# A change to a kernel

A Trainium2 kernel in raw Bass. Each change is traced through the code before it is run; then its result is given, and at the end why.

## The inputs

From the reference program:

~~~python
kernel_name = 'mk_gnn_resnorm_d4_gnn_r32_4f6c92'
~~~

The reference program's inputs, by name, type and shape:

~~~text
x: float32 [50000, 128]
src: int32 [25000]
dst: int32 [25000]
edge_attr_64: float32 [25000, 64]
L0_gnn_W1: float32 [128, 64]
L0_gnn_al1: float32 [4, 16]
L0_gnn_ar1: float32 [4, 16]
L0_gnn_b1: float32 [64]
L0_gnn_W2: float32 [64, 128]
L0_gnn_al2: float32 [1, 128]
L0_gnn_ar2: float32 [1, 128]
L0_gnn_b2: float32 [128]
L1_gnn_W: float32 [128, 128]
L1_gnn_b: float32 [128]
L2_gnn_W1: float32 [192, 128]
L2_gnn_b1: float32 [128]
L2_gnn_W2: float32 [128, 128]
L2_gnn_b2: float32 [128]
L2_gnn_Wm: float32 [128, 128]
L2_gnn_bm: float32 [128]
L2_gnn_Wx: float32 [128, 128]
L2_gnn_bx: float32 [128]
L2_gnn_Ws: float32 [128, 128]
L2_gnn_bs: float32 [128]
L3_gnn_W: float32 [128, 128]
L3_gnn_att: float32 [1, 256]
L3_gnn_bias: float32 [128]
~~~

## The kernel

This version passes the check below. Parts that the changes do not touch are left out, as marked.

~~~python
from contextlib import ExitStack
import concourse.bass as bass
from concourse import mybir
F32 = mybir.dt.float32
BF16 = mybir.dt.bfloat16
F16 = mybir.dt.float16
I32 = mybir.dt.int32
U32 = mybir.dt.uint32
U8 = mybir.dt.uint8
ALU = mybir.AluOpType
ACT = mybir.ActivationFunctionType
X = mybir.AxisListType.X
P = 128
N, E, F = 50000, 25000, 128
HEADS, HID = 4, 16
HF = HEADS * HID
FW = HF + HEADS
XW = FW + 3
PW = XW + HEADS
HW = HF + 2
EF = 64
GT = 4
GE = GT * P
NG = -(-E // GE)
NT = NG * GT
CH = 2 * P
HI = -(-N // P)
NQ = NT * P // CH
EP = NT * P
GA = (NG + 1) // 2
GB = NG - GA
TA, EA = GA * GT, GA * GE
QA = EA // CH
RING = 4
BODIES = NG // RING
NJ = N // P
NTAIL = N - NJ * P
NQD = 2 * NG
NC = NQD * GT
CN = 5
# ... lines 41 to 43 left out
NR = (NT * FW + 2 * GE) // GE
# ... lines 45 to 49 left out
assert NG % RING == 1 and NQ * 2 == NT and NJ == (NQD - 1) * GT + 2
def program(nc, x, src, dst, ea, W1, al1, ar1, b1, W2, al2, ar2, b2, L1W, L1b,
            M1, m1, M2, m2, Mm, bm, Mx, bx, Ms, bs, W3, att, b4, out):
    def dram(name, shape, dt=F32):
        return nc.dram_tensor(name, shape, dt, kind="Internal").ap()
# ... lines 55 to 70 stand in the diff
        def sb(name, shape, dt=F32):
            return ctx.enter_context(nc.sbuf_tensor(name, shape, dt))
        def sem(name):
            return ctx.enter_context(nc.semaphore(name))
        bank = [ctx.enter_context(nc.psum_tensor(f"bank{n}", [P, 512], F32)) for n in range(8)]
        ident = sb("ident", [P, P])
# ... lines 77 to 79 left out
        W2_s = sb("W2_s", [HF + 1, F])
        W2x = sb("W2x", [HF, HF + 2])
# ... lines 82 to 101 left out
        hrow = sb("hrow", [P, HW])
        iota = sb("iota", [P, HI], F16)
        pcol = sb("pcol", [P, 1])
        hpad = sb("hpad", [P, 1])
        dlo = sb("dlo", [P, NT])
        dhi = sb("dhi", [P, NT])
        shi = sb("shi", [P, NT])
# ... lines 109 to 114 stand in the diff
        cv = sb("cv", [P, 10, CH])
        first = sb("first", [P, CH])
        last = sb("last", [P, CH])
        contb = sb("contb", [P, 2, CH], U8)
        keepf = sb("keepf", [P, CH])
# ... lines 120 to 122 left out
        head = sb("head", [P, CH])
# ... lines 124 to 126 left out
        linkf = sb("linkf", [P, NQ])
        linkb = sb("linkb", [P, NQ])
        linkfp = sb("linkfp", [P, NQ])
        linkbp = sb("linkbp", [P, NQ])
        endd = sb("endd", [P, 2])
        cont = sb("cont", [P, EP], U8)
        idx = sb("idx", [P, 4, NT + 8], I32)
        SRC, DST, FIRST, HID = range(4)
        X1I, X3I = DST, HID
        lastR = sb("lastR", [P, NT])
        invR = sb("invR", [P, NT])
        big = sb("big", [P, NT * FW + 2 * GE])
        feat = big[:, 0:NT * FW].rearrange("p (t f) -> p t f", f=FW)
        def part(start, n):
            return big[:, start * GE:start * GE + n]
# ... lines 142 to 151 left out
        xload = sb("xload", [P, 2, GT, F])
        xloadf = xload[:, :, :, :].rearrange("p r t f -> p r (t f)")
        ring = sb("ring", [P, RING, 2, GT, F])
# ... lines 155 to 164 left out
        before, after, raw, tmpw = zz[:, 0:NQ], zz[:, NQ:2 * NQ], zz[:, 2 * P:3 * P], zz[:, 3 * P:4 * P]
# ... lines 166 to 182 left out
        est = sb("est", [P, NT, 2])
        ecov = sb("ecov", [P, NT, CN])
        alpha3, found = dlo[:, :], dhi
# ... lines 186 to 191 left out
        logit, own = feat[:, :, HF:HF + 1], feat[:, :, HF + 1]
        alpha = sb("alpha", [P, NT, HEADS])
        logit4, own4 = alpha[:, :, 1:2], alpha[:, :, 2]
        carry = sb("carry", [P, 4, HEADS])
        R1 = G
        bnd = hidt[:, 0:1].bitcast(I32)
        bndf = hidt[:, 1:2]
        spare = ring[:, 3, 1, :, :].rearrange("p t f -> p (t f)")
        W2d, crow, cB = spare[:, 0:2 * HW], spare[0:HEADS, 2 * HW:2 * HW + P], spare[:, 400:401]
# ... lines 201 to 206 stand in the diff
        ohlo = [xloadf.rearrange("p r e -> p (r e)").bitcast(BF16)[:, n * GE:(n + 1) * GE].rearrange("p (c n) -> p c n", n=P)
                for n in range(4)]
# ... lines 209 to 217 left out
        cvf = cv[:, :, :].rearrange("p n c -> p (n c)")
        etemps = [cvf[:, n * NT:(n + 1) * NT] for n in range(4)]
        ntemps = [cvf[:, 4 * NT + n * NC:4 * NT + (n + 1) * NC] for n in range(4)]
# ... lines 221 to 225 left out
        rload = ring[:, :, 1]
# ... lines 227 to 235 left out
        def S(name):
            return sem_of(shared(name)[0])
        SHARED = {
# ... lines 239 to 245 stand in the diff
            "mm": (1, {"a": 1, "b": 1, "d": 1, "e": 1, "h": 1}),
            "z": (1, {"c": 1, "d": 1, "e": 1, "f": 1, "h": 1}),
# ... lines 248 to 281 left out
        def need(eng, name, n, per=1):
            if n > 0:
                wait(eng, name, n * per)
# ... lines 285 to 304 left out
        def slot_done(eng, name, i, j, per, lag=0):
            n = i + 1 - lag
            if isinstance(n, int) and n <= 0:
                return
            wait(eng, f"{name}{j}", n * per)
        class Chain:
# ... lines 311 to 313 left out
            def do(self, ins):
                ins.then_inc(S("dve_chain"), 1)
                Chain.done += 1
                return ins
            def hold(self):
                self.eng.wait_ge(S("dve_chain"), Chain.done)
            def link(self, ins):
                self.do(ins)
                self.hold()
        def four(g):
            return bass.ds(g * GT, GT)
# ... lines 325 to 358 left out
        def prep_loads(eng, half):
            eng.wait_ge(S("pads"), 1)
            for to, frm in (edges[:4], edges[4:])[half]:
                eng.dma_start(to, frm).then_inc(S("edges"), 16)
            if half:
                for n, frm in ((SRC, src), (DST, dst)):
                    eng.dma_start(idx[:, n, GT:GT + RING * GT], frm[0:RING * GE].rearrange("(c p) -> p c", p=P),
                                  allow_slow_non_contiguous=True).then_inc(S("idx0"), 16)
            for to, frm in loads[half::2]:
                eng.dma_start(to, frm).then_inc(S("weights"), 16)
        def prep_sync(sp):
            prep_loads(sp, 0)
            sp.wait_ge(S("srclo"), 1)
            sp.dma_start(srclo_d.rearrange("(q c) -> q c", c=CH), srclo[0:NQ, :]).then_inc(S("srclo_out"), 16)
            sp.wait_ge(S("cont_made"), 2)
            sp.dma_start(cont_d[0, :].rearrange("(q c) -> q c", c=CH), contb[0:NQ, 0, :]).then_inc(S("cont_out"), 16)
            sp.dma_start(cont_d[1, :].rearrange("(q c) -> q c", c=CH), contb[0:NQ, 1, :]) \
                .then_inc(S("cont_out"), 16)
            sp.wait_ge(S("cont_out"), 32)
            for n in range(2):
                k = (EA, EP - EA)[n]
                sp.dma_start(cont[n * HF:(n + 1) * HF, 0:k], cont_d[0, n * EA:n * EA + k].partition_broadcast(HF)) \
                    .then_inc(S("cont_in"), 16)
            sp.wait_ge(S("srclo_out"), 16)
            sp.wait_ge(S("hrow"), 1)
# ... lines 384 to 389 stand in the diff
            nc.gpsimd.iota(iota_i[:], [[1, HI]], base=0, channel_multiplier=0).then_inc(S("iotas"), 1)
# ... lines 391 to 396 stand in the diff
            nc.gpsimd.memset(after, 1.0).then_inc(made, 1)
            pool.wait_ge(made, 4)
            nc.gpsimd.affine_select(out=tri, in_=tri, compare_op=ALU.is_ge, fill=0.0, base=0,
                                    pattern=[[1, P]], channel_multiplier=-1).then_inc(made, 1)
            nc.gpsimd.affine_select(out=ident[:], in_=ident[:], compare_op=ALU.not_equal, fill=1.0, base=0,
                                    pattern=[[-1, P]], channel_multiplier=1).then_inc(made, 1)
            nc.gpsimd.affine_select(out=before, in_=before, compare_op=ALU.is_gt, fill=0.0, base=0,
                                    pattern=[[1, NQ]], channel_multiplier=-1).then_inc(made, 1)
            nc.gpsimd.affine_select(out=after, in_=after, compare_op=ALU.is_gt, fill=0.0, base=0,
                                    pattern=[[-1, NQ]], channel_multiplier=1).then_inc(made, 1)
        def prep_tensor(pe):
            pe.wait_ge(S("shapes"), 8)
            pe.wait_ge(S("prep_dve"), PREP_DVE["ends"])
            nc.tensor.transpose(bank[5][0:NQ, 0:NQ], cv[0:NQ, 1, 0:1].to_broadcast([NQ, NQ]), ident[0:NQ, 0:NQ])
            nc.tensor.transpose(bank[5][0:NQ, P:P + NQ], cv[0:NQ, 1, CH - 1:CH].to_broadcast([NQ, NQ]),
                                ident[0:NQ, 0:NQ]).then_inc(S("prep_pe"), 1)
            pe.wait_ge(S("prep_dve"), PREP_DVE["links"])
            nc.tensor.matmul(bank[6][0:NQ, 0:1], linkf[0:NQ, :], cv[0:NQ, 6, CH - 1:CH], start=True, stop=True)
            nc.tensor.matmul(bank[6][0:NQ, 1:2], linkb[0:NQ, :], cv[0:NQ, 7, 0:1],
                             start=True, stop=True).then_inc(S("prep_pe"), 1)
            pe.wait_ge(S("prep_dve"), PREP_DVE["tomake"])
            for m in range(5):
                if m % 2 == 0 and m:
                    pe.wait_ge(S("torow"), m)
                for r in range(2):
                    ins = nc.tensor.transpose(bank[m % 2][:, r * P:r * P + NQ],
                                              rowsrc[m][0:NQ, r * P:(r + 1) * P], ident[0:NQ, 0:NQ])
                ins.then_inc(S("rowps"), 1)
            pe.wait_ge(S("torow"), 5)
            pe.wait_ge(S("weights"), 16 * LOADS)
            nc.tensor.transpose(bank[0][:, 0:P], raw, ident[:])
            nc.tensor.transpose(bank[0][:, P:2 * P], W3_s[:], ident[:]).then_inc(S("prep_pe"), 1)
            pe.wait_ge(S("prep_dve"), PREP_DVE["biasc"])
            for n in range(4):
                ins = nc.tensor.transpose(bank[1][:, n * P:(n + 1) * P], biasc[:, n, :], ident[:])
            ins.then_inc(S("prep_pe"), 1)
            nc.tensor.transpose(bank[7][:, 0:P], bias[:, 2, :], ident[:]).then_inc(S("prep_pe"), 1)
# ... lines 434 to 442 left out
            nc.tensor.matmul(bank[4][:, 0:HW], hcol, W2x[:, 0:HW], start=True, stop=True).then_inc(S("prep_pe"), 1)
        rowsrc = [cv[:, 0, :], cv[:, 2, :], cv[:, 4, :], last, cv[:, 5, :]]
        raw4 = [msg[:, 0, n, :] for n in range(4)]
        def prep_vector(v):
            c = Chain(v)
            for t in (e_src, e_dst, e_prev, e_next):
                c.do(v.memset(t[:], 0 if t is e_src else N))
            c.hold()
# ... lines 451 to 457 stand in the diff
            c.do(v.tensor_copy(rc1[:], rc_i[:]))
            for t in (cross, ecov):
# ... lines 460 to 463 left out
            for n, t in ((0, e_src), (1, e_dst), (8, e_prev), (9, e_next)):
                c.do(v.tensor_copy(cv[:, n, :], t[:]))
            c.do(v.tensor_scalar(lo_i[:], e_src[:], P - 1, None, ALU.bitwise_and))
            c.hold()
            v.tensor_copy(srclo, lo_i[:]).then_inc(S("srclo"), 1)
            q = slice(0, NQ)
            v.sem_inc(S("prep_dve"), 1)
            c.do(v.tensor_tensor(first[:], cv[:, 1, :], cv[:, 8, :], ALU.not_equal))
            c.do(v.tensor_tensor(last[:], cv[:, 1, :], cv[:, 9, :], ALU.not_equal))
            v.tensor_tensor(contb[:, 0, :], cv[:, 1, :], cv[:, 8, :], ALU.is_equal).then_inc(S("cont_made"), 1)
            v.tensor_tensor(contb[:, 1, :], cv[:, 1, ::-1], cv[:, 9, ::-1], ALU.is_equal).then_inc(S("cont_made"), 1)
            c.hold()
            c.do(v.tensor_scalar(keepf[:], first[:], -1.0, 1.0, ALU.mult, ALU.add))
            c.do(v.tensor_scalar(keepb[:], last[:], -1.0, 1.0, ALU.mult, ALU.add))
            c.hold()
            c.do(v.memset(keepf[:, 0:1], 0.0))
            c.do(v.memset(keepb[:, CH - 1:CH], 0.0))
            c.do(v.tensor_scalar(head[:], cv[:, 1, :], cv[:, 1, 0:1], None, ALU.is_equal))
            c.do(v.tensor_scalar(tail[:], cv[:, 1, :], cv[:, 1, CH - 1:CH], None, ALU.is_equal))
            c.hold()
# ... lines 484 to 508 left out
            for m in range(5):
                v.wait_ge(S("rowps"), m + 1)
                to = idx[:, m, GT:GT + NT] if m < 3 else (lastR if m == 3 else invR)[:, :]
                q0 = RING * GT // 2 if m < 2 else 0
                to = to.rearrange("p (q r) -> p r q", r=2)[:, :, q0:]
                v.tensor_copy(to, bank[m % 2][:, 0:2 * P].rearrange("p (r q) -> p r q", r=2)[:, :, q0:NQ]) \
                    .then_inc(S("torow"), 1)
            v.wait_ge(S("torow"), 5)
# ... lines 517 to 539 left out
            c.hold()
# ... lines 541 to 547 left out
            c.hold()
# ... lines 549 to 557 left out
            c.do(v.tensor_scalar(b1c[:, 2:3], b1c[:, 0:1], 0.0, None, ALU.max))
            v.wait_ge(S("b1exp"), 1)
            c.hold()
# ... lines 561 to 567 stand in the diff
                c.do(v.tensor_scalar(cols_i[n], idx[:, kind, GT:GT + NT], by, None, op))
            c.hold()
            for to, frm in ((dlo, cols_i[0]), (dhi, cols_i[1]), (shi, cols_i[2])):
                c.do(v.tensor_copy(to[:], frm))
            c.do(v.tensor_scalar(hpad[:], pcol[:], float(EP + 1), None, ALU.add))
            c.hold()
# ... lines 574 to 580 left out
        def gather(pool, to, table, kind, g, done):
            for c in range(GT):
                nc.gpsimd.indirect_dma_start(
                    to(c), None, table, bass.IndirectOffsetOnAxis(ap=idx[:, kind, (g + 1) * GT + c:(g + 1) * GT + c + 1].bitcast(U32), axis=0)
                ).then_inc(done, 16)
        def scatter(pool, frm, table, kind, g, done):
            for c in range(GT):
                nc.gpsimd.indirect_dma_start(
                    table, bass.IndirectOffsetOnAxis(ap=idx[:, kind, (g + 1) * GT + c:(g + 1) * GT + c + 1].bitcast(U32), axis=0), frm(c), None,
                    bounds_check=N - 1, oob_is_err=False).then_inc(done, 16)
# ... lines 591 to 598 left out
        def norm_var(v, tag):
            def stage(i, j):
                count(v, tag + "_bn", i, j)
                pause(v)
                for k in range(GT):
                    ins = v.bn_aggr(mv[:, 0, k, :], stats[:, k, :])
                ins.then_inc(S(tag + "_var"), 1)
            return stage
# ... lines 607 to 634 left out
        Q = slice(0, NQ)
        def softmax_tensor(pe, turn, nh, lg, work, spread, own=None):
            ee, fs, bs_ = work[3], work[4], work[5]
            fm, bm_ = work[1], work[2]
            if spread is not None:
                kind = spread[0]
                link = linkf if kind is first else linkb
                at = slice(CH - 1, CH) if kind is first else slice(0, 1)
# ... lines 643 to 689 left out
        def softmax_vector(v, turn, nh, work, spread, guard, to):
# ... lines 691 to 749 left out
            c.hold()
            v.sem_inc(S("sm_sum"), 1)
            if spread is None:
# ... lines 753 to 758 left out
                c.hold()
                v.sem_inc(S("half_dve"), 1)
            c.link(v.tensor_tensor(flat(tot), flat(fs), flat(ee), ALU.subtract))
            c.link(v.tensor_tensor(flat(tot), flat(tot), flat(bs_), ALU.add))
            v.wait_ge(S("sm_sumcarry"), turn + 1)
            c.link(v.tensor_copy(carry[Q, 2, 0:nh], bank[6][Q, 0:nh]))
            c.link(v.tensor_copy(carry[Q, 3, 0:nh], bank[6][Q, nh:2 * nh]))
            for n, edge in ((2, head), (3, tail)):
                for h in range(nh):
                    c.do(v.scalar_tensor_tensor(tot[Q, h, :], edge[Q, :], carry[Q, n, h:h + 1], tot[Q, h, :],
                                                ALU.mult, ALU.add))
                c.hold()
            if guard:
                c.link(v.tensor_scalar(flat(tot), flat(tot), guard, None, ALU.add))
            c.link(v.reciprocal(flat(fs), flat(tot)))
            c.link(v.tensor_tensor(flat(ee), flat(ee), flat(fs), ALU.mult))
# ... lines 775 to 781 stand in the diff
                                              ident[0:nh, 0:nh].unsqueeze(2).to_broadcast([nh, nh, HF // nh]), ALU.mult,
                                              ALU.mult))
                v.sem_inc(S("half_dve"), 1)
            v.wait_ge(S("sm_back"), turn + 1)
            for r in range(2):
                c.do(v.tensor_copy(to.rearrange("p (q r) h -> p r h q", r=2)[:, r, :, :],
                                   bank[r][:, 0:nh * NQ].rearrange("p (h q) -> p h q", h=nh)))
            c.hold()
        def softmax_scalar(a, turn, nh, work):
            a.wait_ge(S("sm_centred"), turn + 1)
            nc.scalar.activation(work[3][Q].rearrange("p h c -> p (h c)"), work[0][Q].rearrange("p h c -> p (h c)"),
                                 ACT.Exp).then_inc(S("sm_exp"), 1)
        xmain = x[0:NJ * P, :].rearrange("(p j) f -> p j f", p=P)
        omain = out[0:NJ * P, :].rearrange("(p j) f -> p j f", p=P)
        def quad_load(sp, q, to, done):
            if q < NQD - 1:
                sp.dma_start(to, xmain[:, q * GT:(q + 1) * GT, :]).then_inc(done, 32)
            else:
                sp.dma_start(to[:, 0:2, :], xmain[:, NJ - 2:NJ, :]).then_inc(done, 16)
                sp.dma_start(to[0:NTAIL, 2, :], x[NJ * P:N, :]).then_inc(done, 16)
        def quad_store(sp, q, frm, done):
            if q < NQD - 1:
                sp.dma_start(omain[:, q * GT:(q + 1) * GT, :], frm).then_inc(done, 32)
            else:
                sp.dma_start(omain[:, NJ - 2:NJ, :], frm[:, 0:2, :]).then_inc(done, 16)
                sp.dma_start(out[NJ * P:N, :], frm[0:NTAIL, 2, :]).then_inc(done, 16)
        def quad_in(eng, q):
            eng.wait_ge(S(f"dq{q % DQ}"), 32 * (q // DQ + 1))
        def a_pool(pool):
            def step(i, j):
# ... lines 812 to 814 left out
                if g == RING:
                    pool.wait_ge(S("torow"), 2)
# ... lines 817 to 845 left out
        def a_tensor(pe):
            def hist_add(g):
                need(pe, "hist_oh", g + 1)
                for c in range(GT):
                    t = GT * g + c
                    k = min(P, E - t * P)
                    ins = nc.tensor.matmul(bank[1][:, 0:HI], ohlo[g % 4][0:k, c, :], ohhi[g % 4][0:k, c, :],
                                           start=t == 0, stop=t == NT - 1)
                ins.then_inc(S("hist_mm"), 1)
            def stat_turn(q):
                quad_in(pe, q)
                need(pe, "n_dxT", q)
                for k in range(GT):
                    ins = nc.tensor.transpose(bank[0][:, k * P:(k + 1) * P], dq[:, q % DQ, k, :], ident[:])
                ins.then_inc(S("n_dtr"), 1)
            def products(q):
                g, h = q // 2, q % 2
                need(pe, "n_dxT", q + 1)
                if h == 0:
                    need(pe, "n_dots", g - 1)
                for k in range(GT):
                    at = 4 * (GT * h + k)
                    ins = nc.tensor.matmul(bank[4 + g % 2][:, at:at + 4], dxT[:, h, k * P:(k + 1) * P], bT[:],
                                           start=True, stop=True)
                ins.then_inc(S("n_dmm"), 1)
            def turn(g):
                for n in range(2):
# ... lines 873 to 877 left out
                    for c in range(GT):
                        ins = nc.tensor.transpose(bank[2 + n][:, c * P:(c + 1) * P], ring[:, g % RING, n, c, :],
                                                  ident[:])
                    ins.then_inc(S("a_tr"), 1)
            def project(g):
# ... lines 883 to 885 left out
                for c in range(GT):
                    o = bank[6 + s][:, c * PW:(c + 1) * PW]
# ... lines 888 to 894 stand in the diff
                    turn(g)
                    products(2 * g)
# ... lines 897 to 901 left out
        def a_scalar(a):
            def stat_columns(q):
                need(a, "n_dtr", q + 1)
                need(a, "n_dmm", q - 1)
                nc.scalar.activation(dxT[:, q % 2, :], bank[0][:], ACT.Copy).then_inc(S("n_dxT"), 1)
            def columns(g):
                s, j = g % 2, g % RING
                need(a, "a_mm", g - 1)
                for n in range(2):
# ... lines 911 to 914 left out
                    nc.scalar.activation(xT[:, s, n, :], bank[2 + n][:], ACT.Copy).then_inc(S("a_xT"), 1)
            def feats(g):
                need(a, "a_mm", g + 1)
                o = bank[6 + g % 2][:, 0:GT * PW].rearrange("p (c f) -> p c f", f=PW)
                nc.scalar.activation(feat[:, four(g), :], o[:, :, 0:FW], ACT.Copy)
                nc.scalar.activation(ecov[:, four(g), 0:3], o[:, :, FW:XW], ACT.Copy)
                nc.scalar.activation(alpha[:, four(g), :], o[:, :, XW:PW], ACT.Copy).then_inc(S("a_feat"), 1)
# ... lines 922 to 930 left out
        def a_vector(v):
            def build(n):
                s = n % 4
                need(v, "hist_mm", n - 3)
                for c in range(GT):
                    t = GT * n + c
                    v.tensor_scalar(ohlo[s][:, c, :], iota[:, 0:P], dlo[:, t:t + 1], None, ALU.is_equal)
                    ins = v.tensor_scalar(ohhi[s][:, c, :], iota[:], dhi[:, t:t + 1], None, ALU.is_equal)
                ins.then_inc(S("hist_oh"), 1)
            def seen(g):
                gathered(v, "a", g, GT * 16)
                need(v, "a_agg", g)
                for k in range(GT):
                    v.bn_stats(stats[:, k, :], ring[:, g % RING, 0, k, :])
# ... lines 945 to 949 left out
            def moments(g):
# ... lines 951 to 953 left out
                for k in range(2 * GT):
                    ins = v.bn_aggr(stat[:, 2 * GT * g + k, :], stats[:, GT + k, :])
                ins.then_inc(S("a_agg"), 1)
            def dots_in(g):
                need(v, "n_dmm", 2 * g + 2)
                v.tensor_copy(cross[:, 2 * GT * g:2 * GT * (g + 1), 0:4],
                              bank[4 + g % 2][:, 0:8 * GT].rearrange("p (k n) -> p k n", n=4)) \
                    .then_inc(S("n_dots"), 1)
            c = Chain(v)
            c.do(v.tensor_copy(bndf, bnd))
            c.do(v.tensor_copy(spans, idx[:, DST, GT:GT + TA]))
            c.hold()
# ... lines 966 to 972 stand in the diff
                        build(g + 2)
                    moments(g)
# ... lines 975 to 980 left out
            v.tensor_tensor(feat[:, :, HF:FW], feat[:, :, HF:FW], alpha[:], ALU.add)
# ... lines 982 to 1099 left out
        def rows_of_biases(v):
            ch = Chain(v)
            def step():
                for t in range(GT):
                    for k, n in ((0, 1), (1, 2), (2, 3), (3, None), (4, 0)):
                        row = ones[0:32, :] if n is None else biasc[0:32, n, :]
                        at = ident[0:32, CN * t + k:CN * t + k + 1]
# ... lines 1107 to 1113 left out
        RATES = (3, 7, 11, 15, 19)
        def b_vector(v):
# ... lines 1116 to 1138 left out
            extra = dict(zip(RATES, [edge[0], map_table(v), edge[1], rows_of_biases(v), edge[2]]))
# ... lines 1140 to 1196 left out
        def b_scalar(a):
# ... lines 1198 to 1207 left out
            def rows(j):
# ... lines 1209 to 1211 left out
                    for k in range(n):
                        wait(a, f"b_out{2 * s + k}", 16 * (j // 2))
# ... lines 1214 to 1223 stand in the diff
                if j < GA:
                    split(j)
                if j >= 2:
                    rows(j - 2)
                if j in extra:
# ... lines 1229 to 1257 stand in the diff
                need(pool, "c_hid", g + 1)
                need(pool, "c_copy", g + 1 - RING)
                gather(pool, lambda c: ring[:, j, 0, c, 0:HW], hidden_e, HID, g, S(f"c_in{j}"))
            at_tiles(step)
        sx = xTf[:, 0:2 * GE].rearrange("p (s e) -> p s e", s=2)
        def local_tensor(pe):
            def factors(g):
                need(pe, "s_ecT", g)
                nc.tensor.transpose(bank[6][0:GT * CN, 0:P], ecov[:, four(g), :].rearrange("p t k -> p (t k)"),
                                    ident[:]).then_inc(S("s_tr"), 1)
            def local(g):
# ... lines 1269 to 1272 left out
                nc.tensor.matmul(bank[5 + 2 * s][:], ident[:], rload[:, g % RING].rearrange("p t f -> p (t f)"), start=True, stop=False)
# ... lines 1274 to 1276 left out
        def local_scalar(a):
            def factors(g):
                need(a, "s_tr", g + 1)
                need(a, "s_mm", g - 3)
                nc.scalar.activation(hcT[g % 4], bank[6][0:GT * CN, 0:P], ACT.Copy).then_inc(S("s_ecT"), 1)
# ... lines 1282 to 1290 left out
        def local_store(sp, g):
            need(sp, "s_row", g + 1)
            sp.dma_start(edge_row(x3s_e, g), sx[:, g % 2, :]).then_inc(S(f"s_out{g % 2}"), 16)
# ... lines 1294 to 1320 left out
        def node_sum(v, q, to, b):
            need(v, "o_mm", q + 1)
            need(v, "o_x", q + 1)
            v.tensor_tensor(to, b[:].rearrange("p (t f) -> p t f", f=F), to, ALU.add).then_inc(S("o_row"), 1)
        def c_vector(v):
            ch = Chain(v)
            LEAD = 3
            def hot(n):
                v.wait_ge(S(f"slb{n % 4}"), 16 * (n // 4 + 1))
                need(v, "look_mm", GT * (n - 2))
                v.tensor_scalar(oht[n % 3], slb[n % 4], pcol[:], None, ALU.is_equal).then_inc(S("look_oh"), 1)
# ... lines 1332 to 1357 left out
            extra = {8: node[0], 17: node[1], 26: node[2], 35: node[3], 36: scaled}
# ... lines 1359 to 1363 left out
            for g in range(NG):
# ... lines 1365 to 1370 left out
                if g in extra:
                    extra[g]()
            one, x1i = cv[:, 4, 0:NT], cv[:, 5, 0:NT]
            ch.link(v.tensor_scalar(one, found[:], 0.0, None, ALU.is_equal))
            ch.link(v.tensor_tensor(x1i, one, rc1[:], ALU.mult))
            ch.link(v.scalar_tensor_tensor(idx[:, X1I, GT:GT + NT], x1i, -1.0, found[:], ALU.add, ALU.add))
# ... lines 1377 to 1388 stand in the diff
                slot_done(a, "c_out", g // RING, g % RING, 16, 1)
                norm_apply(z[:, g % 2], outr[:, g % RING], est[:, four(g), :]).then_inc(S("c_row"), 1)
# ... lines 1391 to 1397 stand in the diff
            factors, local = local_scalar(a)
            for g in range(NG + 3):
# ... lines 1400 to 1407 left out
                if g in extra:
                    extra[g]()
# ... lines 1410 to 1480 left out
        def attend_pool(pool, tag, table, kind, rev):
            def step(i, j):
                g = RING * i + j
                count(pool, tag + "_row", i, j)
                scatter(pool, lambda c: outr[:, j, c, :], table, kind, NG - 1 - g if rev else g, S(f"{tag}_sc{j}"))
            at_tiles(step)
            for j in range(RING):
                wait(pool, f"{tag}_sc{j}", GT * 16 * (BODIES + (j == 0)))
        def linear_sync(sp, tag, table, to, rev, used, more=None, also=()):
# ... lines 1490 to 1494 left out
            def rows(i, j):
# ... lines 1496 to 1502 left out
            def store(i, j):
                g = RING * i + j
                count(sp, tag + "_row", i, j)
                sp.dma_start(edge_row(to, NG - 1 - g if rev else g), outf[:, j, :]).then_inc(S(f"{tag}_out{j}"), 16)
# ... lines 1507 to 1518 left out
        def e_tensor(pe):
# ... lines 1520 to 1534 left out
            def edges(i, j):
# ... lines 1536 to 1539 left out
                for c in range(GT):
                    ins = nc.tensor.transpose(bank[6 + s][0:EF, c * P:(c + 1) * P], e_ea[:, j, c, :], ident[:])
                ins.then_inc(S("e_eatr"), 1)
            def back(i, j):
# ... lines 1544 to 1547 left out
                for c in range(GT):
                    ins = nc.tensor.transpose(bank[4 + s][:, c * P:(c + 1) * P], outr[:, j, c, :], ident[:])
# ... lines 1550 to 1552 left out
        e_eaT = [t[0:EF] for t in (dqf[:, 0, :], dqf[:, 1, :], dqf[:, 2, :], xTf[:, 2 * GE:3 * GE])]
        e_xT = [dqf[:, 3, :], dqf[:, 4, :], xTf[:, 0:GE], xTf[:, GE:2 * GE]]
        def e_turn_sync(sp):
# ... lines 1556 to 1561 stand in the diff
                full = n // P
                sp.dma_start(e_ea[:, j, 0:full, :], ea[base:base + full * P, :].rearrange("(c p) f -> p c f", p=P)) \
                    .then_inc(S(f"e_xs{j}"), 16 if n % P else 32)
                if n % P:
                    sp.dma_start(e_ea[0:n % P, j, full, :], ea[base + full * P:E, :]).then_inc(S(f"e_xs{j}"), 16)
# ... lines 1567 to 1569 left out
            def rows(i, j):
                need(sp, "e_xT", RING * i + j + 1)
                sp.dma_start(x2T_e[RING * i + j], e_xT[j]).then_inc(S(f"e_xo{j}"), 16)
            return (-2, load), (2, edges), (5, rows)
        def e_vector(v):
# ... lines 1575 to 1585 left out
            def add_bias(i, j):
                s = j % 2
# ... lines 1588 to 1596 stand in the diff
                norm_sqrt(a, "e", i, j)
                count(a, "e_st", i, j)
                need(a, "e_xtr", RING * i + j + 1 - RING)
                norm_apply(z[:, s], outr[:, j], rn[:, s]).then_inc(S("e_row"), 1)
            def edges(i, j):
# ... lines 1602 to 1606 left out
                nc.scalar.activation(e_eaT[j], bank[6 + s][0:EF, :], ACT.Copy).then_inc(S("e_eaT"), 1)
            def back(i, j):
# ... lines 1609 to 1613 left out
                nc.scalar.activation(e_xT[j], bank[4 + s][:], ACT.Copy).then_inc(S("e_xT"), 1)
            pipeline(a, [(1, edges), (2, step), (4, back)])
        f_x = ring[:, :, 0].rearrange("p s t f -> p s (t f)")
        f_ea = ring[0:EF, :, 1].rearrange("p s t f -> p s (t f)")
        def reverse_masks(sp, to):
            sp.dma_start(to.rearrange("p (q c) -> p q c", c=CH),
                         cont_d[1, :].rearrange("(q c) -> q c", c=CH)[::-1, :].partition_broadcast(P)) \
                .then_inc(S("cont_in"), 16)
        def f_sync(sp):
# ... lines 1623 to 1628 left out
            def store(i, j):
                g = NG - 1 - (RING * i + j)
                count(sp, "f_row", i, j)
                sp.dma_start(edge_row(x3_e, g), outf[:, j, :]).then_inc(S(f"f_out{j}"), 16)
# ... lines 1633 to 1665 left out
        def f_scalar(a):
# ... lines 1667 to 1676 left out
            def means(i, j):
# ... lines 1678 to 1681 left out
                for c in range(GT):
                    ins = nc.scalar.activation(zA[:, s, c, :], f_rows(s, c)[:, 0:F], ACT.Copy,
# ... lines 1684 to 1690 left out
            def root(i, j):
                norm_sqrt(a, "f", i, j)
# ... lines 1693 to 1699 stand in the diff
        def f_vector(v):
            def scale(i, j):
# ... lines 1702 to 1735 left out
            def residual(i, j):
# ... lines 1737 to 1740 left out
                for n in range(2):
                    rows = bank[4 + s + 2 * n][:].rearrange("p (t n f) -> p t n f", t=2, n=2)[:, :, 1, :]
# ... lines 1743 to 1746 left out
        def g_pool(pool):
            def step(i, j):
                g = RING * i + j
                to = g_rows(g)
# ... lines 1751 to 1757 left out
        def g_vector(v):
            c = Chain(v)
            def step(g):
# ... lines 1761 to 1770 left out
                v.tensor_copy(logit4[:, four(g), 0], dots[:, 0:GT, 1]).then_inc(S("g_dot"), 1)
# ... lines 1772 to 1783 left out
        def g_tensor(pe):
            def factors(q):
# ... lines 1786 to 1788 left out
                nc.tensor.transpose(bank[q % 2][0:GT * CN, 0:P], node_factors(q), ident[:]).then_inc(S("o_tr"), 1)
            def rows(q):
# ... lines 1791 to 1799 left out
        def g_scalar(a):
            for q in range(QC, NQD):
# ... lines 1802 to 1804 left out
                nc.scalar.activation(ecT[q % 4], bank[q % 2][0:GT * CN, 0:P], ACT.Copy).then_inc(S("o_cT"), 1)
# ... lines 1806 to 1843 left out
        def _(sp):
# ... lines 1845 to 1864 left out
            linear_sync(sp, "h", x3_e, None, True, "_z", xs_e)
            barrier(sp)
        @block.gpsimd
        def _(pool):
# ... lines 1869 to 1875 left out
            barrier(pool)
            barrier(pool)
# ... lines 1878 to 1884 stand in the diff
            attend_pool(pool, "h", out, FIRST, True)
            barrier(pool)
        @block.tensor
        def _(pe):
# ... lines 1889 to 1892 left out
            softmax_tensor(pe, 0, HEADS, feat[:, :, HF:FW], wide, None)
# ... lines 1894 to 1897 left out
            softmax_tensor(pe, 1, 1, logit[:, :, 0:1], slim, (last,), own)
            barrier(pe)
            attend_tensor(pe, "d", HF, W2_s, 0)
# ... lines 1901 to 1907 left out
            softmax_tensor(pe, 2, 1, logit4, slim, (first,), own4)
# ... lines 1909 to 1977 left out
~~~

## The check

Each version is built for the chip and then run in the instruction-level simulator with its race detector on. The run must end, and the outputs must be finite and agree with the reference within bounds. A version can fail by a data race, a semaphore race, a deadlock, NaN or inf, wrong values, a read of memory that it has not written, or a refusal by the build. The simulator fills memory that was never written with NaN and refuses most reads of bytes that still belong to an earlier tile.

## Change 1, to the kernel above

~~~diff
--- before.py
+++ after.py
@@ -55,16 +55,15 @@
     hidden_e = dram("hidden_e", (EP + P, HW))
     srclo_d = dram("srclo_d", (EP,), BF16)
     x1_t = dram("x1_t", (2 * EP, F))
-    x3_t = dram("x3_t", (N + EP, F))
+    x3_t = dram("x3_t", (2 * EP, F))
     xd_e = dram("xd_e", (NG, P, GT * F))
     xsrc_e = dram("xsrc_e", (NG, P, GT * F))
     x1_e = x1_t[0:EP, :].rearrange("(g p c) f -> g p (c f)", p=P, c=GT)
     x1s_e = x1_t[EP:2 * EP, :].rearrange("(g p c) f -> g p (c f)", p=P, c=GT)
-    x3s_e = x3_t[N:N + EP, :].rearrange("(g p c) f -> g p (c f)", p=P, c=GT)
-    x3_n = x3_t[0:N, :]
+    x3_e = x3_t[0:EP, :].rearrange("(g p c) f -> g p (c f)", p=P, c=GT)
+    x3s_e = x3_t[EP:2 * EP, :].rearrange("(g p c) f -> g p (c f)", p=P, c=GT)
     x2T_e = dram("x2T_e", (NG, P, GE))
     eaT_e = dram("eaT_e", (NG, EF, GE))
-    x3_e = dram("x3_e", (NG, P, GT * F))
     xs_e = dram("xs_e", (NG, P, GT * F))
     cont_d = dram("cont_d", (2, EP), U8)
     with ExitStack() as ctx:
@@ -109,6 +108,7 @@
         table = sb("table", [P, 2, HI], BF16)
         rc1 = sb("rc1", [P, NT])
         hidt = sb("hidt", [P, GT])
+        oddp = sb("oddp", [P, 1])
         DBt = sb("DB", [P, GT, F])
         DB, tri = DBt[0:32], DBt[:, 0, :]
         wmean = sb("wmean", [P, 4])
@@ -201,6 +201,9 @@
         mal = ring[:, 2, 1, :, :].rearrange("p t f -> p (t f)")[:, 0:TA * HEADS].rearrange("p (t h) -> p t h", h=HEADS)
         spans = cv[:, 9, 0:TA]
         own2 = big[:, 0:2 * TA * FW].rearrange("p (a t f) -> p a t f", a=2, f=FW)[:, :, :, HF + 1]
+        firstpos = cv[:, 4, 0:2 * TA]
+        firstpos2 = firstpos.rearrange("p (a t) -> p a t", a=2)
+        srcfirst = feat[:, :, HF + 2]
         brow = xlast[0:1, 0:GE]
         zf, Gf = (t.rearrange("p s e -> p (s e)") for t in (z[:, :, :, :].rearrange("p s t f -> p s (t f)"), G[:, :, :]))
         xTf = xT[:, :, :, :].rearrange("p s n e -> p (s n e)")
@@ -239,7 +242,7 @@
             "in": (4, {"a": GT * 16, "c": GT * 16, "e": GT * 16, "g": GT * 16}),
             "out": (4, {"a": 16, "b": 16, "c": 16, "d": 16, "e": 16, "f": 16, "g": 16}),
             "xs": (4, {"e": 32, "f": 32, "h": 16}),
-            "sc": (4, {"f": GT * 16, "h": GT * 16}),
+            "sc": (4, {"h": GT * 16}),
             "ld": (4, {"c": 16, "d": 16, "e": 16, "g": 16, "h": 16}),
             "tr": (1, {"a": 2, "b": 1, "d": 1, "e": 1, "h": 1}),
             "scan": (1, {"b": 1, "d": 1, "e": 1, "h": 1}),
@@ -384,6 +387,7 @@
             sp.dma_start(hidden_e[EP:EP + P, :], hrow[:]).then_inc(S("hrow_out"), 16)
         iota_i, pcol_i, lo_i = part(6, HI).bitcast(I32), part(7, 1).bitcast(I32), part(8, CH).bitcast(I32)
         rc_i = part(12, NT).bitcast(I32)
+        pos_i, odd_i = part(13, CH).bitcast(I32), part(14, 1).bitcast(I32)
         cols_i = [part(9 + n, NT).bitcast(I32) for n in range(3)]
         def prep_pool(pool):
             made = S("shapes")
@@ -391,6 +395,8 @@
             nc.gpsimd.iota(pcol_i[:], [[P, 1]], base=0, channel_multiplier=1).then_inc(S("iotas"), 1)
             nc.gpsimd.iota(rc_i[:].rearrange("p (g c) -> p g c", c=GT), [[GE, NG], [1, GT]], base=EP + 1,
                            channel_multiplier=GT).then_inc(S("iotas"), 1)
+            nc.gpsimd.iota(pos_i[:].rearrange("p (r c) -> p r c", r=2), [[1, 2], [GT, P]], base=0,
+                           channel_multiplier=CH).then_inc(S("iotas"), 1)
             nc.gpsimd.memset(tri, 1.0).then_inc(made, 1)
             nc.gpsimd.memset(ident[:], 0.0).then_inc(made, 1)
             nc.gpsimd.memset(before, 1.0).then_inc(made, 1)
@@ -451,7 +457,11 @@
             v.memset(e_prev[0:1, 0:1], -1).then_inc(S("pads"), 1)
             c.do(v.memset(idx[:, :, 0:GT], 0))
             c.do(v.memset(idx[:, :, GT + NT:], 0))
-            v.wait_ge(S("iotas"), 3)
+            v.wait_ge(S("iotas"), 4)
+            c.link(v.tensor_scalar(odd_i, pcol_i, 1, None, ALU.bitwise_and))
+            c.do(v.memset(hrow[:, HF + 1:HW], 0.0))
+            c.link(v.tensor_scalar(oddp[:], odd_i, float(2 - CH), None, ALU.mult))
+            c.do(v.tensor_scalar(cv[:, 3, :], pos_i[:], oddp[:], None, ALU.add))
             c.do(v.memset(table[:], 0.0))
             c.do(v.tensor_copy(iota[:], iota_i[:]))
             c.do(v.tensor_copy(pcol[:], pcol_i[:]))
@@ -561,7 +571,7 @@
             c.link(v.scalar_tensor_tensor(b1c[:, 3:4], b1c[:, 3:4], -1.0, b1c[:, 2:3], ALU.add, ALU.add))
             v.tensor_scalar(hcol, ones[0:HF, :], b1c[0:HF, 3:4], None, ALU.mult).then_inc(S("hcol"), 1)
             v.wait_ge(S("prep_pe"), PREP_PE["hrow0"])
-            v.tensor_copy(hrow[:], bank[4][:, 0:HW]).then_inc(S("hrow"), 1)
+            v.tensor_copy(hrow[:, 0:HF + 1], bank[4][:, 0:HF + 1]).then_inc(S("hrow"), 1)
             v.wait_ge(S("idx0"), 32)
             for n, kind, op, by in ((0, DST, ALU.bitwise_and, P - 1), (1, DST, ALU.logical_shift_right, 7),
                                     (2, SRC, ALU.logical_shift_right, 7)):
@@ -775,7 +785,7 @@
             v.sem_inc(S("sm_alpha"), 1)
             if spread is None:
                 v.wait_ge(S("half_pe"), 2)
-                v.wait_ge(S("b_zero"), 2)
+                v.wait_ge(S("b_zero"), 1)
                 c.link(v.tensor_copy(carry[0:nh, 0, 0:1], bank[5][0:nh, 0:1]))
                 c.link(v.scalar_tensor_tensor(crow[:, HF:P].rearrange("p (h d) -> p h d", h=nh),
                                               bank[4][0:nh, 0:HF].rearrange("p (h d) -> p h d", h=nh), carry[0:nh, 0, 0:1],
@@ -888,7 +898,20 @@
                     nc.tensor.matmul(o[:, 0:XW], xT[:, s, 0, c * P:(c + 1) * P], W1x[:], start=True, stop=True)
                     ins = nc.tensor.matmul(o[:, XW:PW], xT[:, s, 1, c * P:(c + 1) * P], W1r[:], start=True, stop=True)
                 ins.then_inc(S("a_mm"), 1)
+            def first_carry():
+                pe.wait_ge(S("torow"), 6)
+                nc.tensor.matmul(bank[4][Q, P:P + 1], linkf[Q, :], cv[Q, 5, CH - 1:CH], start=True, stop=True) \
+                    .then_inc(S("rowps"), 1)
+            def first_turn():
+                pe.wait_ge(S("torow"), 7)
+                for r in range(2):
+                    ins = nc.tensor.transpose(bank[4][:, (1 + r) * P:(1 + r) * P + NQ], cv[Q, 6, r * P:(r + 1) * P],
+                                              ident[Q, Q])
+                ins.then_inc(S("rowps"), 1)
+            extra = {3: first_carry, 7: first_turn}
             for g in range(NG + 1):
+                if g in extra:
+                    extra[g]()
                 if g < NG:
                     hist_add(g)
                     stat_turn(2 * g)
@@ -966,7 +989,23 @@
             c.link(v.tensor_scalar(spans, spans, bndf, None, ALU.is_equal))
             build(0)
             build(1)
+            def first_scan():
+                c.link(v.tensor_tensor(cv[Q, 4, :], first[Q, :], cv[Q, 3, :], ALU.mult))
+                v.tensor_tensor_scan(cv[Q, 5, :], keepf[Q, :], cv[Q, 4, :], 0.0, ALU.mult, ALU.add) \
+                    .then_inc(S("torow"), 1)
+            def first_join():
+                v.wait_ge(S("rowps"), 6)
+                c.link(v.tensor_copy(carry[Q, 0, 0:1], bank[4][Q, P:P + 1]))
+                v.scalar_tensor_tensor(cv[Q, 6, :], head[Q, :], carry[Q, 0, 0:1], cv[Q, 5, :], ALU.mult, ALU.add) \
+                    .then_inc(S("torow"), 1)
+            def first_rows():
+                v.wait_ge(S("rowps"), 7)
+                c.link(v.tensor_copy(firstpos[:, 0:NT].rearrange("p (q r) -> p r q", r=2),
+                                     bank[4][:, P:3 * P].rearrange("p (r q) -> p r q", r=2)[:, :, Q]))
+            extra = {1: first_scan, 5: first_join, 9: first_rows}
             for g in range(NG + 1):
+                if g in extra:
+                    extra[g]()
                 if g < NG:
                     seen(g)
                     if g + 2 < NG:
@@ -1214,10 +1253,10 @@
                 to = outf[:, 2 * s:2 * s + n, 0:GT * HW].rearrange("p a (t f) -> p a t f", f=HW)
                 for k in range(2):
                     ps = b_rows(j, k)[:, 0:4 * HW].rearrange("p (t a f) -> p a t f", t=2, f=HW)
-                    ins = nc.scalar.activation(to[:, :, 2 * k:2 * k + 2, :], ps[:, 0:n], ACT.Copy)
-                ins.then_inc(S("b_row"), 1)
-                need(a, "b_row", j + 1)
-                nc.scalar.activation(own2[:, 0:n, j * GT:(j + 1) * GT], to[:, :, :, HF + 1], ACT.Copy)
+                    nc.scalar.activation(to[:, :, 2 * k:2 * k + 2, 0:HF + 1], ps[:, 0:n, :, 0:HF + 1], ACT.Copy)
+                    nc.scalar.activation(own2[:, 0:n, j * GT + 2 * k:j * GT + 2 * k + 2], ps[:, 0:n, :, HF + 1], ACT.Copy)
+                nc.scalar.activation(to[:, :, :, HF + 1], firstpos2[:, 0:n, j * GT:(j + 1) * GT], ACT.Copy) \
+                    .then_inc(S("b_row"), 1)
             root = rates_scalar(a, 3, "e", etemps)
             extra = {RATES[0]: root[0], RATES[2]: root[1], RATES[4]: root[2]}
             for j in range(GA + 2):
@@ -1229,29 +1268,17 @@
                     extra[j]()
         def b_pool(pool):
             nc.gpsimd.memset(spare[:, :], 0.0).then_inc(S("b_zero"), 1)
-            nc.gpsimd.memset(xload[:], 0.0).then_inc(S("b_zero"), 1)
         def b_sync(sp):
-            sp.wait_ge(S("b_zero"), 2)
+            sp.wait_ge(S("b_zero"), 1)
             for n in range(2):
                 sp.dma_start(W2d[n * HF:(n + 1) * HF, n * HW:(n + 1) * HW], W2x[:]).then_inc(S("b_w2"), 16)
-            main = x3_n[0:NJ * P, :].rearrange("(p j) f -> p j f", p=P)
-            rows = xload[:, :, :, :].rearrange("p r t f -> p (r t) f")
-            def fill(k):
-                at = k * 2 * GT
-                n = min(2 * GT, NJ - at)
-                sp.dma_start(main[:, at:at + n, :], rows[:, 0:n, :]).then_inc(S("b_fill"), 16)
-            for k in range(NG // 2):
-                fill(k)
-            sp.dma_start(x3_n[NJ * P:N, :], rows[0:NTAIL, 0, :]).then_inc(S("b_fill"), 16)
             for j in range(GA):
                 need(sp, "b_row", j + 1)
                 for n in range(2 if j < GB else 1):
                     sp.dma_start(hidden_row(n * GA + j), outf[:, 2 * (j % 2) + n, 0:GT * HW]) \
                         .then_inc(S(f"b_out{2 * (j % 2) + n}"), 16)
-                fill(NG // 2 + j)
             for j in range(RING):
                 wait(sp, f"b_out{j}", 16 * len(range(j, NG, RING)))
-            sp.wait_ge(S("b_fill"), 16 * (NG + 1))
         def c_pool(pool):
             def step(i, j):
                 g = RING * i + j
@@ -1377,12 +1404,9 @@
         def x3_indices(v):
             c = Chain(v)
             one, x3i = cv[:, 4, 0:NT], cv[:, 5, 0:NT]
-            c.do(v.tensor_scalar(one, found[:], 0.0, None, ALU.is_equal))
-            c.do(v.tensor_scalar(x3i, rc1[:], float(N - EP - 1), None, ALU.add))
-            c.hold()
-            c.link(v.tensor_tensor(x3i, x3i, idx[:, SRC, GT:GT + NT], ALU.subtract))
-            c.link(v.tensor_tensor(x3i, x3i, one, ALU.mult))
-            c.link(v.tensor_tensor(idx[:, X3I, GT:GT + NT], x3i, idx[:, SRC, GT:GT + NT], ALU.add))
+            c.link(v.tensor_scalar(one, found[:], 0.0, None, ALU.is_equal))
+            c.link(v.scalar_tensor_tensor(x3i, rc1[:], -1.0, one, ALU.add, ALU.mult))
+            v.tensor_tensor(idx[:, X3I, GT:GT + NT], x3i, srcfirst, ALU.add).then_inc(S("torow"), 1)
         def c_scalar(a):
             def apply(g):
                 need(a, "c_z", g + 1)
@@ -1391,7 +1415,7 @@
             def copy(g):
                 gathered(a, "c", g, GT * 16)
                 nc.scalar.activation(feat[:, four(g), 0:HF], ring[:, g % RING, 0, :, 0:HF], ACT.Copy)
-                nc.scalar.activation(logit[:, four(g), 0], ring[:, g % RING, 0, :, HF], ACT.Copy) \
+                nc.scalar.activation(feat[:, four(g), HF:HF + 3:2], ring[:, g % RING, 0, :, HF:HW], ACT.Copy) \
                     .then_inc(S("c_copy"), 1)
             nroot = rates_scalar(a, 4, "n", ntemps)
             extra = {8: nroot[0], 17: nroot[1], 26: nroot[2], 35: nroot[3]}
@@ -1556,6 +1580,7 @@
             def load(i, j):
                 g = RING * i + j
                 if g == 2 * RING:
+                    sp.wait_ge(S("torow"), 8)
                     reverse_masks(sp, contr)
                 need(sp, "e_eatr", g - 3)
                 base, n = g * GE, min(GE, E - g * GE)
@@ -1588,9 +1613,10 @@
                 count(v, "e_zp", i, j)
                 v.tensor_tensor(z[:, s], z[:, s], bias[:, 1:2, :].to_broadcast([P, GT, F]), ALU.add) \
                     .then_inc(S("e_z"), 1)
+            x3_indices(v)
             pipeline(v, [(0, scanning(v, "e", P)), (2, norm_rate(v, "e")), (1, residual),
                          (2, norm_shift(v, "e", True)), (1, add_bias), (2, norm_mask(v)), (1, norm_stats(v, "e")),
-                         (1, norm_var(v, "e"))], [lambda: x3_indices(v)])
+                         (1, norm_var(v, "e"))])
         def e_scalar(a):
             def step(i, j):
                 s = j % 2
@@ -1693,7 +1719,6 @@
             def apply(i, j):
                 s = j % 2
                 count(a, "f_st", i, j)
-                slot_done(a, "f_sc", i, j, GT * 16, 1)
                 slot_done(a, "f_out", i, j, 16, 1)
                 norm_apply(z[:, s], outr[:, j], rn[:, s]).then_inc(S("f_row"), 1)
             pipeline(a, [(-1, relu), (0, message), (3, apply), (0, columns), (2, means), (2, root)])
@@ -1878,7 +1903,6 @@
             barrier(pool)
             e_pool(pool)
             barrier(pool)
-            attend_pool(pool, "f", x3_n, FIRST, True)
             barrier(pool)
             g_pool(pool)
             barrier(pool)
~~~

### Trace

1. Hunks in order.
 - `x3_t` shrinks to `(2 * EP, F)`; `x3_e` becomes its rows 0..EP and `x3s_e` rows EP..2EP.
 - New `oddp`, `firstpos` (cv row 4), `srcfirst` (feat column HF+2).
 - `SHARED["sc"]` loses f.
 - New `pos_i`, `odd_i` (parts 13 and 14), a fourth iota, and cv row 3 filled.
 - `hrow` column HF+1 is zeroed.
 - `b_zero` waits fall to 1.
 - PE gains `first_carry` and `first_turn` (bank 4, `rowps` 6 and 7). DVE gains `first_scan`, `first_join`, `first_rows` (`torow` 6 and 7, `carry`, cv rows 4 to 6).
 - `b_scalar` writes own2 from PSUM and firstpos into the hidden rows.
 - The zero fill, the xload memset and the f scatter go.
 - `x3_indices` is rewritten, moved to the head of `e_vector`, and raises `torow` to 8. `c_scalar` copies two columns. The reverse-mask load waits for `torow` 8.

2. Sizes: NG=49, NT=196, NQ=98, EP=25088, GA=25, GB=24, TA=100. Is the position formula right? Edge q·256+r·128+c is in tile 2q+r, so its row in "(g p c)" order is 512·(q//2)+4c+2·(q%2)+r, or 256q+4c+r+(2−256)·(q%2). `pos_i` gives 256q+r+4c and `oddp` gives (2−CH)·odd. For q=1, r=0, c=0 both give 2. Values stay near 25000, exact in fp32.

3. Producers in prep: four Pool iotas meet `v.wait_ge(S("iotas"), 4)`. `odd_i` and `oddp` are linked before their readers. The `hrow` memset touches column 65 only and the later copy columns 0..64. The next link after the memset waits for the chain count, so it has landed before `S("hrow")` rises. Parts 13 and 14 end by column 7169, inside 14352. Whether lines 142-151 or 484-508 use those parts or cv row 3 is left out.

4. Is the scan sound? `first*pos` is kept within a row by keepf. Rows wholly inside a segment contribute 0 at their last column, so the `linkf` sum carries only the opening row's position, which head adds. firstpos takes 196 columns; with n=1 at j=24, `firstpos2` reads columns 96..99, and for a=1 j stops at 23, reaching column 195. No unwritten column is read.

5. Does the wait cycle close? `first_scan` starts DVE trip 1; PE trip 3 waits for `torow` 6; DVE trip 5 waits for `rowps` 6; PE trip 7 waits for `torow` 7; DVE trip 9 waits for `rowps` 7. PE reaching trip 3 needs `hist_oh` 3, from `build(2)` in DVE trip 0, and `n_dots` at most 1 from the printed lines. Each wait looks about two trips back on the other engine, so no cycle appears. Each semaphore has one incrementing engine, with distinct thresholds: no semaphore race here.

6. What else uses bank 4 in this phase? `products(q)` writes `bank[4 + g % 2][:, at:at + 4]`, columns 0..31, and `dots_in(g)` reads `bank[4 + g % 2][:, 0:8 * GT]` on DVE. For even g that is bank 4. The existing guard is `need(pe, "n_dots", g - 1)`: before g=4 writes bank 4, dots_in(0..2) are done, so bank reuse is ordered.

7. Does `first_carry` have such a guard? It runs at the head of PE trip 3, behind `pe.wait_ge(S("torow"), 6)` only, and DVE trip 1 satisfies that. PE's newest printed `n_dots` wait is the one for g=2, value 1, which covers dots_in(0). dots_in(2) becomes ready once `n_dmm` reaches 6, with products(5), and reads bank 4 on partitions 0..127. The matmul writes `bank[4][Q, P:P + 1]`, the same bank in all four quadrants. `hist_oh` waits do not imply it: `build(3)` is in DVE trip 1. No printed line orders the two.

8. Do disjoint columns 0..31 and 128 save it? The Trainium skill's PSUM page states that different engines on one bank and quadrant collide even at disjoint columns, a TensorE write against a VectorE read included, and that guarding goes by bank and quadrant rather than address. So the columns do not close it.

9. The other three places: `first_turn` at PE trip 7 writes bank 4 columns 128..353 while dots_in(6) may still read bank 4; its wait is `torow` 7, from DVE trip 5. `first_join` at DVE trip 5 reads bank 4 behind `rowps` 6, while PE may run products(8) and (9) of g=4, for which it needs only `n_dots` 3. `first_rows` at DVE trip 9 faces products(16) and (17) likewise. The odd trips favour parity in time but put no semaphore between the accesses. Lines 897-901 and 975-980, placing the odd products and dots_in, are left out; neither the printed waits nor those helpers' own waits close the gap.

10. Phase b: own2 is filled from PSUM, then the hidden column HF+1 from firstpos; the last ACT increments `b_row`, once per j as before. The removed same-engine wait guarded a read of `to` that no longer exists. The fill's DMA waits leave with the fill. `spare` is still zeroed before `b_zero` 1.

11. Phase c on: columns HF and HF+2 receive HF and HF+1 of the gathered row; own at HF+1 is untouched. Unfound edges read 0 from `hrow`, so X3I = rc1−1 = EP+row, under 2EP. Found edges get the first position in `x3_e`, where the reversed scan leaves the total. The contr load now follows `torow` 8, after the srcfirst read. The final `f_out` wait and any other e-phase user of `big` are left out.

12. Weighing: indices, counts and shapes agree. The standing fault is the unordered sharing of bank 4 by PE and DVE, first at `first_carry` against dots_in(2). Detection depends on the bank being judged rather than the bytes, so a pass stays possible. The forecast is a PSUM bank race.

Verdict before the run: it fails with a data race (chance of passing: 42 in 100).

### Result

The version failed with a data race.

~~~text
PsumBankConflict: PSUM bank conflict (core 0): DVE READ(bank4) and the earlier PE WRITE(bank4) both use PSUM bank 4, partitions 0-31, and nothing orders them: the earlier instruction is PE instruction #129 and engine DVE is only synchronized with PE instructions through #128.
Prior Instruction I-6785 :  PE Matmult wait:S[torow]>=6 out=[dt.float32@bank4_set+128:[[512, 98], [1, 1]]] in=[dt.float32@cv_set+1535:[[2560, 98], [1, 1]], dt.float32@linkf_set:[[98, 98], [1, 98]]] start_tensor_calc=True stop_tensor_calc=True tile_size=(128, 128) tile_position=(0, 0)  update:S[rowps]++1
Current Instruction I-20455 : DVE TensorCopy wait:S[n_dmm]>=6 out=[dt.float32@cross_set+80:[[1960, 128], [5, 8], [1, 4]]] in=[dt.float32@bank4_set:[[512, 128], [1, 32]]]  update:S[n_dots]++1
~~~

## Trying a fix

Step 7 found this, and step 9 its siblings: `first_carry` (`rowps`) writes bank 4 column 128, unordered against `dots_in(2)`, `n_dmm>=6`. One cure covers all: run the three stages before both loops, with PE waiting for `first_rows` before any `products` write.

~~~diff
--- before.py
+++ after.py
@@ -909,8 +909,8 @@
                                               ident[Q, Q])
                 ins.then_inc(S("rowps"), 1)
-            extra = {3: first_carry, 7: first_turn}
+            first_carry()
+            first_turn()
+            pe.wait_ge(S("torow"), 8)
             for g in range(NG + 1):
-                if g in extra:
-                    extra[g]()
                 if g < NG:
                     hist_add(g)
@@ -1003,8 +1003,9 @@
                 c.link(v.tensor_copy(firstpos[:, 0:NT].rearrange("p (q r) -> p r q", r=2),
                                      bank[4][:, P:3 * P].rearrange("p (r q) -> p r q", r=2)[:, :, Q]))
-            extra = {1: first_scan, 5: first_join, 9: first_rows}
+                v.sem_inc(S("torow"), 1)
+            first_scan()
+            first_join()
+            first_rows()
             for g in range(NG + 1):
-                if g in extra:
-                    extra[g]()
                 if g < NG:
                     seen(g)
@@ -1581,5 +1582,5 @@
                 g = RING * i + j
                 if g == 2 * RING:
-                    sp.wait_ge(S("torow"), 8)
+                    sp.wait_ge(S("torow"), 9)
                     reverse_masks(sp, contr)
                 need(sp, "e_eatr", g - 3)
~~~

`torow` 6, `rowps` 6, `torow` 7, `rowps` 7 and `torow` 8 now alternate DVE and PE through bank 4 before `products(0)`. Neither side needs a loop trip of the other, so no cycle appears. `x3_indices` raises the count to 9, and the mask load waits for 9. The risk is a second fault in the left-out users of `big` or `cv`, or a left-out `torow` wait. A pass is more likely than not. Chance of passing: 77 in 100.

The patched version passed the check.

The run confirms that the patched version completes in the simulator without a race or deadlock and with values in bounds; it was not run on a chip. The patch cures the fault. It holds all of PE's phase-a loop, `hist_add` and `stat_turn` included, until `first_rows` has finished, which is more order than bank 4 needs and gives up the overlap of the three stages with the loop. The siblings of step 9 were mended but not tested alone.

## Why change 1 failed

The Trainium skill's PSUM page gives the rule: PE and another engine must be kept apart by bank and quadrant, because accesses collide there even at disjoint columns and the hardware does not arbitrate. Before the change, the printed users of bank 4 in this loop were `products` and `dots_in`, which `n_dmm` and `n_dots` order. Overlap on a chip would raise `PSUM_COLLISION` and can spoil the read.

The trace in hindsight. Steps 7 and 8 decided the case and hold. Steps 5, 7 and 9 lean on the left-out lines 897-901 and 975-980, which place the odd products and `dots_in`. Step 9's other three places were not reached by the failing run; the patched version moves all of them ahead of both loops. It keeps the position formula, the index rewrite and the removed fill, so the questions that steps 2, 3, 4 and 11 raise or leave open are settled for the simulator.

To carry over. When new PE, ACT or DVE work is put in spare columns of a PSUM bank, check that semaphore waits order it, before and after, against every access that another engine makes to the same bank and quadrants; disjoint columns or trip parity do not order it.
